# A change to a kernel

A Trainium2 kernel in raw Bass. Each change is traced through the code before it is run; then its result is given, and at the end why.

## The kernel

This version passes the check below. Parts that the changes do not touch are left out, as marked.

~~~python
from contextlib import ExitStack
import numpy as np
from concourse import mybir
F32 = mybir.dt.float32
F16 = mybir.dt.float16
ALU = mybir.AluOpType
ACT = mybir.ActivationFunctionType
AX = mybir.AxisListType.X
P = 128
C = 192
CB = C - P
SEQ = 16
NT = 8
TOK = NT * P
HALF = TOK // 2
# ... lines 16 to 19 left out
E = 8
HID = 288
NCH = E * HID // P
# ... lines 23 to 26 left out
WS = 16.0
# ... lines 28 to 30 left out
K_ID = 0
# ... lines 32 to 36 left out
K_N = K_TRI + E * E
C_QB0, C_B1, C_LN1WA, C_LN1WB, C_LN1BA, C_LN1BB, C_LN2WA, C_LN2WB, C_LN2BA, C_LN2BB, C_DECA, C_DECB, \
    C_FIRA, C_FIRB, C_BA, C_QB1 = 0, 5, 23, 24, 25, 26, 27, 28, 29, 30, 31, 32, 33, 34, 35, 36
C_N = 41
# ... lines 41 to 45 left out
    LATE[_name] = _at
    _at += _width
LATE_N = _at
EARLY = {"qkv0": 0, "out0": 3 * C, "router": 4 * C}
EARLY_N = 4 * C + E
FULL_N = 6 * C + 3 * C + 3 * C
# ... lines 52 to 66 stand in the diff
        self.latest, self.count, self.total = {}, {}, 0
    def add(self, name, bank=None, by=None, at=None, counted=True):
        if bank is None:
            bank = self.total % 8
        self.bank[name] = bank
        self.before[name] = self.latest.get(bank)
        self.latest[bank] = name
        by = by or f"bank_free{bank}"
        self.count[by] = at or self.count.get(by, 0) + 1
        self.release[name] = (by, self.count[by])
        if counted:
            self.total += 1
            self.done[name] = self.total
def plan_fills():
# ... lines 81 to 85 left out
        for pr in pairs:
# ... lines 87 to 100 left out
    def attention(a):
        for step, hf in ATTENTION_ORDER:
# ... lines 103 to 115 left out
            elif step in ("values0", "values1"):
                for g in range(4):
                    f.add(("va", a, hf, int(step[-1]), g), by="v_dve_ready" if g % 2 == 0 else "v_act_ready")
                f.add(("vb", a, hf, int(step[-1])), by="v_act_ready")
            else:
                for i in range(4 if step in ("st", "ot") else 2):
                    f.add((step, a, hf, i), by={"st": "st_ready", "pt": "pt_ready", "ot": "os_ready"}.get(step))
    attention(0)
    for u in range(UNITS + 1):
        if u < UNITS:
            for n, _, _ in unit_chunks(u):
                f.add(("h", n), bank=n % 4, by="gelu_ready")
            if u == 0:
# ... lines 129 to 134 stand in the diff
            if u == 2:
                for hf in range(2):
                    f.add(("ct", hf), bank=4 + hf, by="ct_ready")
# ... lines 138 to 146 stand in the diff
    kvr(("k", 0), ("v", 0))
    norm("mix1", (2, 3))
    kvr(("k", 1))
    for b in range(3):
        for i in range(2):
            f.add(("gap", b, i), by="gap_read")
        if b == 0:
            kvr(("k", 2))
        for i in range(3):
            f.add(("over", b, i), by="ew_ready")
# ... lines 157 to 162 left out
    for pr in range(4):
# ... lines 164 to 169 left out
    for pr in range(2):
# ... lines 171 to 173 left out
    for pr in range(2):
        f.add(("kv", 0, pr))
    for pr in range(2):
        f.add(("r", 1, pr), by="tanh_ready")
    for pr in range(2):
# ... lines 179 to 190 left out
def build(nc, tok_x, tok_w, tok_wh, tok_g, tok_bt, tok_b, early, moe1, moe2, moe_b2, late, full, cols, rows, consts,
          out):
    f = plan_fills()
    with ExitStack() as ctx:
        def sb(name, shape, dt=F32):
            return ctx.enter_context(nc.sbuf_tensor(name, shape, dt))
        def sem(name):
            return ctx.enter_context(nc.semaphore(name))
        H = sb("H", [P, NT, C])
        K = sb("K", [P, K_N])
        col = sb("col", [P, C_N])
# ... lines 202 to 226 left out
        b2s = sb("b2s", [E, C])
        T_WORDS = 6144
        T = sb("T", [P, T_WORDS])
        BW = HALF + 1
        RW = 3 * BW
        R = sb("R", [P, 14 * RW])
        Q = sb("Q", [P, 6144])
        PS = ctx.enter_context(nc.psum_tensor("PS", [P, 8, 512], F32))
        def bank(name):
            return PS[:, f.bank[name], :]
        Z = T[:, 0:NT * C].rearrange("p (t n) -> p t n", t=NT)
# ... lines 238 to 255 left out
        m1a = R[:, 16384:16384 + M1].bitcast(F16).rearrange("p (l n) -> p l n", l=2)
        m1b = R[:, 16384 + M1:16384 + 2 * M1].bitcast(F16).rearrange("p (l n) -> p l n", l=2)
        m2 = sb("m2", [P, 2, NCH * C], F16)
# ... lines 259 to 266 left out
        O_hi = Q[:, 5376:5888].bitcast(F16).rearrange("p (t k n) -> p t k n", t=4, k=2)
        O_lo = Q[:, 5888:6144].bitcast(F16).rearrange("p (t n) -> p t n", t=4)
        smx = sb("smx", [P, 2, 3, 2 * NH])
        ranks = [v.rearrange("p (l t e f) -> p l t e f", l=2, t=NT, e=E) for v in (Q[:, 5120:6144], R[:, 20480:21504])]
        ge = [Q[:, 512 * i:512 * i + 512] for i in range(3)]
# ... lines 272 to 277 stand in the diff
        sy_bl = Q[:, 1280:1536].bitcast(F16)
        sy_hi = (sy_ah[:, 0:HALF], sy_bh, sy_ah[:, HALF:TOK])
        sy_lo = (sy_al[:, 0:HALF], sy_bl, sy_al[:, HALF:TOK])
        kfr = [Q[:, 1536 + 512 * i:2048 + 512 * i] for i in range(2)]
        kfs = [R[:, 512 * i:512 + 512 * i] for i in range(2)]
        kfh = Q[:, 3072:4608].bitcast(F16).rearrange("p (m n) -> p m n", m=6)
        kfl = Q[:, 4608:6144].bitcast(F16).rearrange("p (m n) -> p m n", m=6)
        kfh = (kfh, R[:, 8192:9728].bitcast(F16).rearrange("p (m n) -> p m n", m=6))
        kfl = (kfl, R[:, 9728:11264].bitcast(F16).rearrange("p (m n) -> p m n", m=6))
        tr_ = R[:, 2048:2048 + 4 * 2 * C].rearrange("p (r n) -> p r n", r=4)
# ... lines 288 to 301 left out
        loaded = {n: sem("in_" + n) for n in ("consts", "cols", "tokg", "early", "moe", "late", "full", "b2")}
# ... lines 303 to 307 left out
        psum_filled = sem("psum_filled")
        bank_free = [sem(f"bank_free{i}") for i in range(8)]
# ... lines 310 to 326 left out
        wlo = sem("wlo")
# ... lines 328 to 335 left out
        p_ready = sem("p_ready")
        pt_ready = sem("pt_ready")
        os_ready = sem("os_ready")
        ot_ready = sem("ot_ready")
        gate_ready = sem("gate_ready")
# ... lines 341 to 346 stand in the diff
        prod_ready = sem("prod_ready")
        re_ready = sem("re_ready")
        M_ready = sem("M_ready")
        ev_ready = sem("ev_ready")
        ew_ready = sem("ew_ready")
# ... lines 352 to 357 left out
        sq_ready = sem("sq_ready")
        kf_ready = sem("kf_ready")
        tanh_ready = sem("tanh_ready")
        ce_ready = sem("ce_ready")
        hw_ready = sem("hw_ready")
# ... lines 363 to 369 stand in the diff
        moe_pieces = []
        for a in range(0, M1, 576):
            moe_pieces.append((raw_m1a[:, a:a + 576], m1a[:, 0, a:a + 576], m1a[:, 1, a:a + 576], WS))
        for a in range(0, M1, 576):
            moe_pieces.append((raw_m1b[:, a:a + 576], m1b[:, 0, a:a + 576], m1b[:, 1, a:a + 576], WS))
# ... lines 375 to 383 stand in the diff
            late_pieces.append((raw_lb[:, a:b], late_b[:, 0, a:b], late_b[:, 1, a:b], WS))
        FW = 6 * C
        for a, b, s in ((0, 576, WS), (576, FW, WS), (FW, FW + 576, 1.0), (FW + 576, FULL_N, WS)):
            late_pieces.append((raw_f[:, a:b], fullp[:, 0, a:b], fullp[:, 1, a:b], s))
        NM, NL, N1 = len(moe_pieces), len(late_pieces), 2 * M1 // 576
        @block.sync
        def _(sp):
            sp.dma_start(K[:], consts).then_inc(loaded["consts"], 16)
            sp.dma_start(gbt[:, 0:32], tok_g).then_inc(loaded["tokg"], 16)
            sp.dma_start(gbt[:, 32:64], tok_bt).then_inc(loaded["tokg"], 16)
            sp.dma_start(tok_in[0], tok_x[0]).then_inc(x_in[0], 16)
            for k in (3, 0, 4, 1):
                sp.dma_start(raw_w[:, k], tok_w[:, k]).then_inc(tokw_in[k], 16)
            sp.dma_start(tok_in[1], tok_x[1]).then_inc(x_in[1], 16)
            for k in (5, 2):
                sp.dma_start(raw_w[:, k], tok_w[:, k]).then_inc(tokw_in[k], 16)
            sp.dma_start(raw_wh, tok_wh).then_inc(tokw_in[6], 16)
            sp.dma_start(tokb[:], tok_b).then_inc(loaded["cols"], 16)
            sp.dma_start(col[:], cols).then_inc(loaded["cols"], 16)
            sp.dma_start(rowr[:], rows).then_inc(loaded["cols"], 16)
            sp.dma_start(tok_in[2], tok_x[2]).then_inc(x_in[2], 16)
            sp.dma_start(raw_early, early).then_inc(loaded["early"], 16)
            sp.dma_start(b2s[:], moe_b2).then_inc(loaded["b2"], 16)
            for t in range(3, NT):
                sp.wait_ge(tokn_ready, t - 2)
                sp.dma_start(tok_in[t % 3], tok_x[t]).then_inc(x_in[t % 3], 16)
            sp.wait_ge(tokw_ready, 1)
            sp.wait_ge(act_step, 2)
            sp.wait_ge(folded, 3)
            sp.wait_ge(bank_free[f.bank["beta"]], f.release["beta"][1])
# ... lines 414 to 422 stand in the diff
                sp.dma_start(out[:, 2 * pr:2 * pr + 2, :], H[:, 2 * pr:2 * pr + 2, :]).then_inc(out_done, 16)
            sp.wait_ge(out_done, 4 * 16)
        @block.gpsimd
        def _(pool):
            nc.gpsimd.memset(mhalf[:], -0.5)
# ... lines 428 to 432 left out
            def one_over_std(n, t, w=1):
                pool.wait_ge(var_ready, n + 1)
                nc.gpsimd.tensor_scalar(ve[:, t:t + w], mv[:, t:t + w, 1], EPS, None, ALU.add).then_inc(pool_step, 1)
                steps[0] += 1
                pool.wait_ge(pool_step, steps[0])
                nc.gpsimd.tensor_tensor(rstd[:, t:t + w], ve[:, t:t + w], mhalf[:, 0:w], ALU.pow).then_inc(rstd_ready, 1)
            def low_part(n, raw, hi, lo):
                pool.wait_ge(whi, n + 1)
                nc.gpsimd.tensor_tensor(lo, raw, hi, ALU.subtract).then_inc(wlo, 1)
# ... lines 442 to 470 left out
            for t in range(4, NT):
                one_over_std(n, t)
                n += 1
            for i, (raw, hi, lo, _) in enumerate(moe_pieces):
                if i == 11:
                    for t in (0, 2):
                        one_over_std(n, t, 2)
                        n += 1
                low_part(i, raw, hi, lo)
            for t in (4, 6):
                one_over_std(n, t, 2)
# ... lines 482 to 496 stand in the diff
                                        ALU.mult).then_inc(ev_ready, 1)
            def denominator(b):
                pool.wait_ge(ew_ready, 3 * b + 3)
                pool.wait_ge(state_ready, b + 1)
                ef, eb = start(Mf, b), start(Mb, b, 1)
# ... lines 502 to 515 left out
        def _(act):
            hn = [0]
            def filled(name):
                act.wait_ge(psum_filled, f.done[name])
            def x_high(phase, pairs_=range(4)):
                for pr in pairs_:
                    name = ("x", phase, pr)
                    filled(name)
                    nc.scalar.activation(X_hi[:, 2 * pr:2 * pr + 2],
                                         bank(name).rearrange("p (t k n) -> p t k n", t=2, k=2),
                                         ACT.Copy).then_inc(hi_ready, 1)
                    hn[0] += 1
            def tok_norm(t):
                act.wait_ge(nbias_ready, t + 1)
                x, n, s_, b = tok_in[t % 3], tx_n[t % 2], rstd[:, t:t + 1], nbias[:, t % 2:t % 2 + 1]
                nc.scalar.activation(n[:, 0:FEAT], x, ACT.Identity, scale=s_, bias=b).then_inc(tokn_ready, 1)
            act.wait_ge(loaded["tokg"], 32)
# ... lines 533 to 542 left out
            nc.scalar.activation(wf[:, 6], raw_wh[:, 0], ACT.Copy, scale=gbt[:, 30:31]).then_inc(act_step, 1)
            nc.scalar.activation(wf[:, 7], raw_wh[:, 1], ACT.Copy, scale=gbt[:, 31:32]).then_inc(act_step, 1)
            tok_norm(1)
            for t in range(NT):
                for i in range(2):
# ... lines 548 to 551 left out
                    nc.scalar.activation(tx_f[t % 2][:, 4 * i:4 * i + 4, :], bank(name), ACT.Copy).then_inc(
# ... lines 553 to 555 left out
                if t == 0:
                    act.wait_ge(loaded["cols"], 48)
                    nc.scalar.activation(col16[:], col[:], ACT.Copy, scale=WS).then_inc(cols_ready, 1)
                    act.wait_ge(loaded["consts"], 16)
                    nc.scalar.activation(id16[:], K[:, K_ID:K_ID + P], ACT.Copy).then_inc(cols_ready, 1)
                    act.wait_ge(const_ready, 1)
                    for a, b, s_ in ((R_OUT, C, WS * WS), (R_RT, E, WS), (R_PJ, C, WS * WS), (R_GT, E, WS)):
                        nc.scalar.activation(row2[0:1, a:a + b], rowr[:, a:a + b], ACT.Copy,
                                             scale=s_).then_inc(cols_ready, 1)
                if t in (1, 2):
                    act.wait_ge(loaded["early"], 16)
                    w = (early_a, early_b)[t - 1]
                    nc.scalar.activation(w[:, 0, :], raw_early[:, t - 1], ACT.Copy, scale=WS).then_inc(wearly, 1)
                if t in (4, 6):
                    x_high("attn0", (t // 2 - 2,))
            def high_part(raw, hi, lo, scale):
                nc.scalar.activation(hi, raw, ACT.Copy, scale=scale).then_inc(act_step, 1)
                ast[0] += 1
                nc.scalar.activation(raw, raw, ACT.Copy, scale=scale).then_inc(whi, 1)
            ast = [2]
            def x_high_affine(phase, pairs_):
                for pr in pairs_:
                    act.wait_ge(xf_ready, xf[0] + 1)
                    xf[0] += 1
                    nc.scalar.activation(X_hi[:, 2 * pr:2 * pr + 2], xt_f[phase][:, pr], ACT.Copy).then_inc(hi_ready, 1)
                    hn[0] += 1
            xf = [0]
            def attention(a, before, spare=lambda step: None):
                cb = C_QB0 if a == 0 else C_QB1
                def values(hf, hl):
                    for g in (1, 3):
                        name = ("va", a, hf, hl, g)
                        filled(name)
                        nc.scalar.activation(VA[:, hl, 8 * g:8 * g + 8, :],
                                             bank(name).bitcast(F16).rearrange("p (s n) -> p s n", s=8),
                                             ACT.Copy).then_inc(v_act_ready, 1)
                    name = ("vb", a, hf, hl)
                    filled(name)
                    nc.scalar.activation(VB[:, hl], bank(name).bitcast(F16).rearrange("p (s n) -> p s n", s=16),
                                         ACT.Copy).then_inc(v_act_ready, 1)
                for step, hf in ATTENTION_ORDER:
                    if (step, hf) in before:
                        before[step, hf]()
                    if step == "qkv":
# ... lines 600 to 602 left out
                        for i, (s, o, m) in enumerate(SLOTS):
                            name = ("qkv", a, hf, s)
                            filled(name)
                            nc.scalar.activation(pairs[s][0:m, 0, :], bank(name)[0:m], ACT.Identity,
                                                 bias=col16[0:m, cb + i:cb + i + 1]).then_inc(hi_ready, 1)
# ... lines 608 to 614 left out
                    elif step == "pt":
                        for pr in range(2):
                            name = (step, a, hf, pr)
                            filled(name)
                            nc.scalar.activation(PT[:, 0, pr], bank(name)[:, 0:3 * P].rearrange("p (k n) -> p k n", k=3),
                                                 ACT.Copy).then_inc(hi_ready, 1)
                            hn[0] += 1
                    elif step == "ot":
                        for pr in range(2):
                            act.wait_ge(os_ready, 4 * (2 * a + hf) + 2 * pr + 2)
                            ts = slice(2 * pr, 2 * pr + 2)
                            nc.scalar.activation(O_hi[:, ts, 0], OS[:, ts, 0], ACT.Copy).then_inc(act_step, 1)
                            ast[0] += 1
                            nc.scalar.activation(O_hi[0:CB, ts, 1], OS[0:CB, ts, 1], ACT.Copy).then_inc(hi_ready, 1)
# ... lines 629 to 634 left out
            def moe_high(step):
                for _ in range(spare_pieces.get(step, 0)):
                    if mp[0] < NM:
                        if mp[0] in (0, N1):
                            act.wait_ge(loaded["moe"], 16 if mp[0] == 0 else 32)
# ... lines 640 to 642 left out
            lp = [0]
            def late_high():
                if lp[0] < NL:
                    if lp[0] == 0:
                        act.wait_ge(loaded["late"], 16)
                    if lp[0] == 2 * len(late_cuts):
                        act.wait_ge(loaded["full"], 16)
                    high_part(*late_pieces[lp[0]])
                    lp[0] += 1
            for u in range(UNITS):
                for n, c, slot in unit_chunks(u):
                    filled(("h", n))
                    if n >= 3:
                        act.wait_ge(hp_ready, n - 2)
                    b = col[:, C_B1 + c:C_B1 + c + 1]
                    nc.scalar.activation(ge[n % 3], bank(("h", n)), ACT.Gelu, bias=b,
                                         scale=1.0 / WS).then_inc(act_step, 1)
                    ast[0] += 1
                    if u >= 2:
                        filled(("y", u - 2, 1))
                    nc.scalar.activation(hgh[slot], bank(("h", n)), ACT.Gelu, bias=b,
                                         scale=1.0 / WS).then_inc(gelu_ready, 1)
                if u == 0:
                    x_high("moe", (2, 3))
                    act.wait_ge(gmax_ready, 1)
                    nc.scalar.activation(gat[:, 1], gat[:, 1], ACT.Exp).then_inc(exp_ready, 1)
                if u == 3:
                    for hf in range(2):
                        name = ("ct", hf)
# ... lines 672 to 684 stand in the diff
                    dst, fn, sc = {"k": (rK, ACT.Copy, 1 / WS), "v": (rV, ACT.Copy, 1 / WS),
                                   "r": (rT, ACT.Tanh, 0.5 / WS)}[n]
                    filled(name)
                    nc.scalar.activation(start(dst, block), bank(name), fn, scale=sc).then_inc(kvr_ready, 1)
            def decays(b):
                dec = C_DECB if b == 1 else C_DECA
                for i, (e1, e2) in enumerate(((start(E1f, b), start(E2f, b)), (start(E1b, b), start(E2b, b)))):
                    name = ("gap", b, i)
                    filled(name)
                    nc.scalar.activation(e2, bank(name), ACT.Relu, bias=col[:, dec:dec + 1]).then_inc(act_step, 1)
                    ast[0] += 1
                    nc.scalar.activation(e1, bank(name), ACT.Relu, bias=ndec[:, b % 2:b % 2 + 1],
                                         scale=-1.0).then_inc(gap_read, 1)
                    act.wait_ge(act_step, ast[0])
                    nc.scalar.activation(e2, e2, ACT.Exp, scale=-1.0).then_inc(re_ready, 1)
                    act.wait_ge(gap_read, 2 * b + i + 1)
                    nc.scalar.activation(e1, e1, ACT.Exp, scale=-1.0).then_inc(re_ready, 1)
            def weights(b):
                fir = C_FIRB if b == 1 else C_FIRA
                for i, e in enumerate((start(Mf, b), start(Mb, b, 1), start(rK, b))):
# ... lines 705 to 707 left out
                    nc.scalar.activation(e, bank(name), ACT.Exp, bias=u).then_inc(ew_ready, 1)
            def sy_high(b):
                act.wait_ge(sy_ready, 2 * b + 1)
                nc.scalar.activation(sy_hi[b], start(E1b, b), ACT.Copy).then_inc(hi_ready, 1)
# ... lines 712 to 726 left out
            def ffn_high(hf):
                for m in range(6):
# ... lines 729 to 732 left out
                    nc.scalar.activation(kfr[m % 2], bank(("kf", hf, m)), ACT.Relu, scale=1 / WS).then_inc(relu_ready, 1)
# ... lines 734 to 736 left out
            def receptance(hf):
                for pr in range(2):
                    name = ("r", hf, pr)
                    filled(name)
                    nc.scalar.activation(tr_[:, 2 * hf + pr], bank(name)[:, 0:2 * C], ACT.Tanh,
                                         scale=0.5 / WS).then_inc(tanh_ready, 1)
# ... lines 743 to 750 left out
            def gated(hf):
# ... lines 752 to 754 left out
                nc.scalar.activation(ceF[:, sl], bank(name), ACT.Copy).then_inc(ce_ready, 1)
                nc.scalar.activation(cstack[0:E, sl], bank(name)[0:E], ACT.Copy).then_inc(act_step, 1)
                nc.scalar.activation(cstack[64:64 + E, sl], bank(name)[0:E], ACT.Copy).then_inc(hi_ready, 1)
                ast[0] += 1
                act.wait_ge(hw_ready, 2 * hf + 1)
                nc.scalar.activation(hw_hi[:, sl], hwF, ACT.Copy).then_inc(hi_ready, 1)
# ... lines 761 to 767 left out
        def _(dve):
# ... lines 769 to 776 left out
            def filled(name):
                dve.wait_ge(psum_filled, f.done[name])
            def released(name):
                dve.wait_ge(bank_free[f.bank[name]], f.release[name][1])
# ... lines 781 to 785 left out
            dve.wait_ge(loaded["consts"], 16)
# ... lines 787 to 797 left out
            def tok_out(t):
                name = ("tok", t)
                filled(name)
                V.tensor_tensor(H[:, t], bank(name)[:, 0:C], tokb[:], ALU.add).then_inc(bank_free[f.bank[name]], 1)
                dve.wait_ge(bank_free[f.bank[name]], f.release[name][1])
            tok_stats(0)
            dve.wait_ge(loaded["tokg"], 32)
# ... lines 805 to 893 left out
            def attention(a, after_pair):
# ... lines 895 to 956 left out
                def outputs_low(hf):
# ... lines 958 to 963 left out
                    for pr in range(2):
# ... lines 965 to 967 left out
                        V.tensor_tensor(O_hi[64:P, sl, 1], OS[0:CB, sl, 1], O_hi[0:CB, sl, 1],
                                        ALU.subtract).then_inc(ot_ready, 1)
                def project(hf):
                    for pr in range(2):
# ... lines 972 to 974 left out
                        V.scalar_tensor_tensor(H[:, t:t + 2],
                                               bank(name)[:, 0:2 * C].rearrange("p (t n) -> p t n", t=2),
                                               1.0 / (WS * WS), H[:, t:t + 2], ALU.mult,
                                               ALU.add).then_inc(bank_free[f.bank[name]], 1)
# ... lines 979 to 1026 left out
            def gate_logits(name, tiles):
# ... lines 1028 to 1031 left out
                V.tensor_scalar(g[:, 0], lg, 1.0 / WS, None, ALU.mult).then_inc(bank_free[f.bank[name]], 1)
# ... lines 1033 to 1035 left out
                V.tensor_tensor(g[:, 1], g[:, 0], gsum[:, 0, tiles][:, :, None].broadcast_to(small),
                                ALU.subtract).then_inc(gmax_ready, 1)
# ... lines 1038 to 1060 left out
            for t in range(NT):
# ... lines 1062 to 1065 left out
                if t == 0:
                    filled("beta")
                    dve.wait_ge(loaded["cols"], 48)
                    V.tensor_tensor(tokb[:], tokb[:], bank("beta")[:, 0:C], ALU.add).then_inc(bank_free[f.bank["beta"]], 1)
                    released("beta")
                if t == 2:
                    dve.wait_ge(cols_ready, 6)
                    for a, b, s in ((R_OUT, C, WS * WS), (R_RT, E, WS), (R_PJ, C, WS * WS), (R_GT, E, WS)):
                        V.scalar_tensor_tensor(row2[32:33, a:a + b], rowr[:, a:a + b], s, row2[0:1, a:a + b], ALU.mult,
                                               ALU.subtract).then_inc(cols_ready, 1)
                if t in (4, 5):
                    w = (early_a, early_b)[t - 4]
                    dve.wait_ge(wearly, t - 3)
                    V.scalar_tensor_tensor(w[:, 1], raw_early[:, t - 4], WS, w[:, 0], ALU.mult,
                                           ALU.subtract).then_inc(early_low, 1)
# ... lines 1081 to 1083 left out
                if t >= 2:
                    ln_norm(t - 2, H, seen[t - 2], t - 2)
            tok_out(NT - 1)
            seen[NT - 1] = ln_stats(NT - 1, H)
            ln_norm(NT - 2, H, seen[NT - 2], NT - 2)
            x_low("attn0", (2,))
            ln_norm(NT - 1, H, seen[NT - 1], NT - 1)
            xc[0] = NT
            attention(0, lambda pr: None)
            norm_tiles(H, tiles=range(4, 8))
# ... lines 1094 to 1099 stand in the diff
                    x_affine_low("mix1", (0, 1))
                if u < UNITS:
                    for n, _, slot in unit_chunks(u):
                        dve.wait_ge(gelu_ready, n + 1)
                        V.tensor_tensor(hgl[slot], ge[n % 3], hgh[slot], ALU.subtract).then_inc(hp_ready, 1)
                if u == 1:
                    gates(slice(0, NT), False)
                    V.tensor_scalar(gat[:, 5], gat[:, 4], 1.0 / WS, None, ALU.mult).then_inc(gate_ready, 1)
                    dve.wait_ge(gate_ready, 1)
                if u:
                    hf, e = divmod(u - 1, E)
                    for pr in range(2):
                        name = ("y", u - 1, pr)
                        filled(name)
                        if e:
                            released(("y", u - 2, pr))
                        for j in range(2):
                            t = 4 * hf + 2 * pr + j
# ... lines 1118 to 1133 stand in the diff
                    V.tensor_scalar(ndec[:], col[:, C_DECA:C_DECB + 1], -1.0, None, ALU.mult)
                    V.tensor_scalar(negid[:], K[:, K_ID:K_ID + P], -1.0, None, ALU.mult)
                    for b in range(3):
                        w = start(rW0, b)
                        link(V.tensor_scalar(w, w, deca[b], None, ALU.add))
# ... lines 1139 to 1141 left out
                if u == UNITS - 1:
# ... lines 1143 to 1190 left out
            def outputs(b):
                dve.wait_ge(kvr_ready, KVR_ORDER.index(("r", b)) + 1)
                name = ("num", b)
                filled(name)
                V.scalar_tensor_tensor(start(Af, b), start(rT, b), 1.0, bank(name), ALU.add,
                                       ALU.mult).then_inc(bank_free[f.bank[name]], 1)
                released(name)
                name = ("den", b)
                filled(name)
                V.reciprocal(start(E2b, b), bank(name)).then_inc(bank_free[f.bank[name]], 1)
                released(name)
# ... lines 1202 to 1207 stand in the diff
                if t % 2 == 0:
                    name = ("wo", t // 2)
                    filled(name)
                    V.scalar_tensor_tensor(Z[:, t:t + 2], bank(name)[:, 0:2 * C].rearrange("p (t n) -> p t n", t=2),
                                           0.5 / WS, Z[:, t:t + 2], ALU.mult, ALU.add).then_inc(
                                               bank_free[f.bank[name]], 1)
                    released(name)
            norm_tiles(Z, wo_out, range(0, 4))
# ... lines 1216 to 1220 left out
            def ffn_low(hf):
                for m in range(6):
# ... lines 1223 to 1229 left out
                    V.tensor_tensor(kfl[hf][:, m], kfs[m % 2], kfh[hf][:, m], ALU.subtract).then_inc(kf_ready, 1)
            def ffn_out(hf):
                for pr in range(2):
# ... lines 1233 to 1236 left out
                    V.scalar_tensor_tensor(uu[:, pr], tr_[:, 2 * hf + pr], 1.0, bank(name)[:, 0:2 * C], ALU.add,
                                           ALU.mult).then_inc(bank_free[f.bank[name]], 1)
# ... lines 1239 to 1248 left out
            def gates_by_rank(hf):
# ... lines 1250 to 1252 left out
                V.tensor_copy(crep1[:, tiles].rearrange("p t (r e) -> p t r e", e=E),
                              gat[:, 5, tiles][:, :, None, :].broadcast_to([P, 4, 16, E])).then_inc(gate_ready, 1)
            def gated(hf):
# ... lines 1256 to 1258 left out
                V.tensor_tensor(cstack[32:32 + E, sl], bank(name)[0:E], cstack[0:E, sl],
                                ALU.subtract).then_inc(bank_free[f.bank[name]], 1)
# ... lines 1261 to 1268 left out
                V.tensor_tensor(hw_lo[:, sl], hwF, hw_hi[:, sl], ALU.subtract).then_inc(hw_ready, 1)
# ... lines 1270 to 1274 left out
        def _(pe):
            T_ = nc.tensor
            def free(name):
                if f.before[name]:
                    by, count = f.release[f.before[name]]
                    pe.wait_ge(readers[by], count)
            def mm(o, w, x, start, stop):
                return T_.matmul(o, w, x, start=start, stop=stop, skip_group_check=True)
            ident = K[:, K_ID:K_ID + P]
            pe.wait_ge(loaded["consts"], 16)
            pe.wait_ge(loaded["tokg"], 32)
# ... lines 1286 to 1294 left out
            def tok_turn(t):
                pe.wait_ge(tokn_ready, t + 1)
                for i in range(2):
# ... lines 1298 to 1302 left out
                    last.then_inc(psum_filled, 1)
            def tok_product(t):
# ... lines 1305 to 1314 left out
                last.then_inc(psum_filled, 1)
            xc = [0]
            def turn(phase, pairs_=range(4)):
                for pr in pairs_:
# ... lines 1319 to 1329 left out
                    last.then_inc(psum_filled, 1)
            def by_rows(o, wa, wb, col0, m, hf, more=()):
                xa, xb = X_hi[:, 4 * hf:4 * hf + 4, 0], X_hi[:, 4 * hf:4 * hf + 4, 1]
                xl = X_lo[:, 4 * hf:4 * hf + 4]
                s = slice(col0, col0 + m)
                mm(o, wa[:, 0, s], xa, True, False)
                mm(o, wa[:, 0, s], xl, False, False)
                mm(o, wa[:, 1, s], xa, False, False)
                mm(o, wb[:, 0, s], xb, False, False)
                for w, x in more:
                    mm(o, w, x, False, False)
                return mm(o, wb[:, 1, s], xb, False, True)
# ... lines 1342 to 1349 left out
            def attention(a, x_pairs, before):
# ... lines 1351 to 1369 left out
                def scores(hf):
# ... lines 1371 to 1375 left out
                    for pr in range(2):
# ... lines 1377 to 1400 left out
                        last.then_inc(psum_filled, 1)
                def values(hf, hl):
                    pe.wait_ge(bd_ready, 3 * (2 * a + hf) + 3)
                    for g in range(4):
# ... lines 1405 to 1409 left out
                        last.then_inc(psum_filled, 1)
# ... lines 1411 to 1418 left out
                    last.then_inc(psum_filled, 1)
                def turn_scores(hf):
                    for pr in range(2):
# ... lines 1422 to 1426 left out
                        last.then_inc(psum_filled, 1)
                def turn_probabilities(hf):
                    for pr in range(2):
# ... lines 1430 to 1435 left out
                        last.then_inc(psum_filled, 1)
                def outputs(hf):
# ... lines 1438 to 1441 left out
                    for pr in range(2):
# ... lines 1443 to 1455 left out
                        for s in range(8):
# ... lines 1457 to 1461 left out
                            for k, r in ((0, slice(0, CB)), (1, slice(CB, P))):
                                last = mm(ob[k][0:CB, 0, ol], VB[r, 1, i], PT[r, 0, pr, 2, ql], False, True)
                                if s == 7:
                                    last.then_inc(psum_filled, 1)
                def project(hf):
                    c1 = EARLY["out0"] if a == 0 else LATE["proj"]
                    for pr in range(2):
# ... lines 1469 to 1475 left out
                        last.then_inc(psum_filled, 1)
# ... lines 1477 to 1493 left out
            def router(name, tiles, wa, wb, at, bias):
# ... lines 1495 to 1498 left out
                last.then_inc(psum_filled, 1)
            beta((3, 0, 4))
            for t in range(NT + 1):
                if t < NT:
                    tok_turn(t)
                if t == 0:
                    beta((1, 5, 2, 6, 7)).then_inc(psum_filled, 1)
# ... lines 1506 to 1513 left out
            pe.wait_ge(wlo, N1)
            for u in range(UNITS + 1):
                if u < UNITS:
                    for n, c, _ in unit_chunks(u):
                        free(("h", n))
                        by_rows(bank(("h", n)), m1a, m1b, P * c, P, u // E).then_inc(psum_filled, 1)
                if u == 0:
# ... lines 1521 to 1548 stand in the diff
                            name = ("ct", hf)
                            free(name)
                            for i in range(4):
                                last = T_.transpose(bank(name)[0:E, P * i:P * i + P], gat[:, 4, 4 * hf + i], ident)
# ... lines 1553 to 1568 stand in the diff
                    c0 = LATE["kvr"] + C * "kvr".index(n)
                    free(name)
                    if block == 1:
                        for hf in range(2):
                            last = by_rows(bank(name)[64 * hf:64 * hf + 64], late_a, late_b, c0 + P, CB, hf)
                    else:
                        last = by_rows(bank(name), late_a, late_b, c0, P, block // 2)
                    last.then_inc(psum_filled, 1)
# ... lines 1577 to 1581 left out
            def added(name, *terms):
# ... lines 1583 to 1585 left out
                last.then_inc(psum_filled, 1)
# ... lines 1587 to 1599 left out
            kvr(("r", 0), ("r", 1), ("r", 2))
            for b in range(3):
                pe.wait_ge(prod_ready, b + 1)
                pe.wait_ge(num_ready, b + 1)
                added(("num", b), (ident, start(Af, b)), (ident, start(rV, b)), (ident, start(Ab, b, 1)))
# ... lines 1605 to 1610 stand in the diff
                pe.wait_ge(sy_ready, 4 + 2 * (pr // 2))
                for j in range(2):
                    t = 2 * pr + j
                    o = bank(name)[:, C * j:C * j + C]
                    x = slice(P * t, P * t + P)
                    mm(o, sy_ah[:, x], late_a[:, 0, c0], j == 0, False)
                    mm(o, sy_al[:, x], late_a[:, 0, c0], False, False)
                    mm(o, sy_ah[:, x], late_a[:, 1, c0], False, False)
# ... lines 1619 to 1626 left out
                last.then_inc(psum_filled, 1)
            def ffn_keys(hf):
                for m in range(6):
# ... lines 1630 to 1633 left out
                    by_rows(bank(name), late_a, late_b, LATE["kf"] + P * m, P, hf).then_inc(psum_filled, 1)
            def receptance(hf):
                for pr in range(2):
# ... lines 1637 to 1642 left out
                    last.then_inc(psum_filled, 1)
            def ffn_values(hf):
                for pr in range(2):
# ... lines 1646 to 1657 left out
                    last.then_inc(psum_filled, 1)
# ... lines 1659 to 1667 left out
            def gated(hf):
# ... lines 1669 to 1673 left out
                last.then_inc(psum_filled, 1)
                name = ("la", hf)
                free(name)
                by_rows(bank(name), late_a, late_b, LATE["la"], P, hf).then_inc(psum_filled, 1)
# ... lines 1678 to 1714 left out
def kernel(**inputs):
# ... lines 1716 to 1759 left out
    late = two([g["L1_attn_Wk_a"].T, g["L1_attn_Wv_a"].T, g["L1_attn_Wr_a"].T, g["L1_attn_Wo_a"].T, g["L1_attn_Wk_f"].T,
# ... lines 1761 to 1776 left out
    for name, a in (("tok_x", tok_x), ("tok_w", tok_w), ("tok_wh", tok_wh), ("tok_g", tok_g), ("tok_bt", tok_bt),
# ... lines 1778 to 1782 left out
        args.append(nc.dram_tensor(name, a.shape, F32, kind="ExternalInput").ap())
    args.append(nc.dram_tensor("out", (P, NT, C), F32, kind="ExternalOutput").ap())
# ... lines 1785 to 1787 left out
~~~

## The check

Each version is built for the chip and then run in the instruction-level simulator with its race detector on. The run must end, and the outputs must be finite and agree with the reference within bounds. A version can fail by a data race, a semaphore race, a deadlock, NaN or inf, wrong values, a read of memory that it has not written, or a refusal by the build. The simulator fills memory that was never written with NaN and refuses most reads of bytes that still belong to an earlier tile. The race detector takes semaphore waits and drains, with what follows from them, as order. Queue order serves between TensorE's matmuls and transposes, except in the row-tile case below; on another engine it does not order a compute instruction's write after an earlier compute instruction's read, whatever the distance. It also counts as data races, when nothing orders them, two engines on one PSUM bank and 32-partition quadrant, reads included; two matmuls from different row tiles of one tiling mode into one bank and quadrant; and two Pool instructions in which different Q7 cores both read or both write the same 16 partitions, the cores being counted from each operand's start partition. A wait on an engine's compute instruction covers its earlier compute instructions. Most reads of SBUF or PSUM bytes last written under another tensor's name are refused, padding included.

## Change 1, to the kernel above

~~~diff
--- before.py
+++ after.py
@@ -52,15 +52,8 @@
 SLOTS = (("QA", 0, P), ("KA", P, P), ("VA", 2 * P, P), ("KVB", 3 * P, P), ("QB", 4 * P, CB))
 UNITS = 2 * E
 def unit_chunks(u):
-    e = u % E
-    n = 2 * u + u // 4
-    chunks = []
-    if e % 4 == 0:
-        chunks.append((n, 2 * E + e // 4, 4 + u // 4 % 2))
-        n += 1
-    else:
-        n += 1
-    return chunks + [(n + i, 2 * e + i, (2 * u + i) % 4) for i in range(2)]
+    return [(2 * u + i, 2 * (u % E) + i, (2 * u + i) % 4) for i in range(2)]
+LEFT = {4: 0, 7: 1, 10: 2, 13: 3}
 class Fills:
     def __init__(self):
         self.bank, self.before, self.done, self.release = {}, {}, {}, {}
@@ -129,6 +122,9 @@
                 f.add(("x", "moe", 2), bank=4, by="x_ready", at=7)
                 f.add(("x", "moe", 3), bank=5, by="x_ready", at=8)
                 f.add("router0", bank=6)
+            if u in LEFT:
+                f.add(("hl", LEFT[u]), bank=5 + 2 * (u % 2), by="left_gelu")
+                f.add(("g", LEFT[u]), bank=4 + 2 * (u % 2))
         if u:
             for pr in range(2):
                 f.add(("y", u - 1, pr), bank=4 + 2 * ((u - 1) % 2) + pr)
@@ -138,9 +134,9 @@
             if u == UNITS - 1:
                 for pr in range(2):
                     f.add(("x", "mix1", pr), bank=pr, by="xf_ready")
-            if u % E == 0:
+            if u - 2 in LEFT:
                 for pr in range(2):
-                    f.add(("b2", 2 * (u // E - 1) + pr), bank=4 + 2 * (u % 2) + pr)
+                    f.add(("z", LEFT[u - 2], pr), bank=4 + 2 * (u % 2) + pr)
     def kvr(*names):
         for name in names:
             f.add(name, by="kvr_ready")
@@ -272,6 +268,10 @@
         hgh = [Q[:, 1536 + 512 * i:1792 + 512 * i].bitcast(F16) for i in range(6)]
         hgl = [Q[:, 1792 + 512 * i:2048 + 512 * i].bitcast(F16) for i in range(6)]
         ctT = Q[0:E, 4608:5632]
+        sel = T[0:E, 4608:4864].rearrange("p (a n) -> p a n", a=2)
+        glf = [R[:, 512 * i:512 * i + 512] for i in range(2)]
+        glh = [R[:, 1024 + 256 * i:1280 + 256 * i].bitcast(F16) for i in range(2)]
+        gll = [R[:, 1536 + 256 * i:1792 + 256 * i].bitcast(F16) for i in range(2)]
         sy_ah = Q[:, 0:512].bitcast(F16)
         sy_al = Q[:, 512:1024].bitcast(F16)
         sy_bh = Q[:, 1024:1280].bitcast(F16)
@@ -341,6 +341,10 @@
         ct_ready = sem("ct_ready")
         gelu_ready = sem("gelu_ready")
         hp_ready = sem("hp_ready")
+        left_gelu = sem("left_gelu")
+        left_high = sem("left_high")
+        left_low = sem("left_low")
+        sel_ready = sem("sel_ready")
         kvr_ready = sem("kvr_ready")
         mx_ready = sem("mx_ready")
         gap_read = sem("gap_read")
@@ -363,7 +367,7 @@
         h_ready = sem("h_ready")
         readers = {"tokx_ready": tokx_ready, "x_ready": x_ready, "xf_ready": xf_ready, "qkv_ready": qkv_ready,
                    "st_ready": st_ready, "v_dve_ready": v_dve_ready, "v_act_ready": v_act_ready, "pt_ready": pt_ready,
-                   "os_ready": os_ready, "ct_ready": ct_ready, "gelu_ready": gelu_ready,
+                   "os_ready": os_ready, "ct_ready": ct_ready, "gelu_ready": gelu_ready, "left_gelu": left_gelu,
                    "kvr_ready": kvr_ready, "gap_read": gap_read, "ew_ready": ew_ready, "relu_ready": relu_ready, "tanh_ready": tanh_ready, "hw_ready": hw_ready}
         readers.update({f"bank_free{i}": bank_free[i] for i in range(8)})
         block = ctx.enter_context(nc.Block())
@@ -375,9 +379,10 @@
         for a in range(0, NCH * C, 576):
             moe_pieces.append((raw_m2[:, a:a + 576], m2[:, 0, a:a + 576], m2[:, 1, a:a + 576], WS))
         late_pieces = []
-        raw_la = T[:, 0:LATE_N]
-        raw_lb = T[:, LATE_N:2 * LATE_N]
-        raw_f = T[:, 0:FULL_N]
+        RAW = 8208
+        raw_la = R[:, RAW:RAW + LATE_N]
+        raw_lb = R[:, RAW + LATE_N:RAW + 2 * LATE_N]
+        raw_f = R[:, RAW + 2 * LATE_N:RAW + 2 * LATE_N + FULL_N]
         late_cuts = [(a, min(a + 576, LATE_N)) for a in range(0, LATE_N, 576)]
         for a, b in late_cuts:
             late_pieces.append((raw_la[:, a:b], late_a[:, 0, a:b], late_a[:, 1, a:b], WS))
@@ -414,9 +419,8 @@
             sp.dma_start(T[:, 0:2 * M1], moe1).then_inc(loaded["moe"], 16)
             sp.wait_ge(wlo, N1)
             sp.dma_start(raw_m2, moe2).then_inc(loaded["moe"], 16)
-            sp.wait_ge(wlo, NM)
-            sp.dma_start(T[:, 0:2 * LATE_N], late).then_inc(loaded["late"], 16)
-            sp.wait_ge(wlo, NM + 2 * len(late_cuts))
+            sp.wait_ge(psum_filled, f.done["ot", 0, 1, 3])
+            sp.dma_start(R[:, RAW:RAW + 2 * LATE_N], late).then_inc(loaded["late"], 16)
             sp.dma_start(raw_f, full).then_inc(loaded["full"], 16)
             for pr in range(4):
                 sp.wait_ge(h_ready, pr + 1)
@@ -482,15 +486,18 @@
                 n += 1
             for i, (raw, hi, lo, _) in enumerate(late_pieces):
                 low_part(NM + i, raw, hi, lo)
+                if 7 <= i < 11:
+                    t = 2 * (i % 2 == 0)
+                    one_over_std(n, t, 2)
+                    n += 1
             pool.wait_ge(wlo, NM + NL)
             nc.gpsimd.tensor_copy(fullp[64:64 + E, 0, FW + 576:FULL_N],
                                   fullp[64:64 + E, 1, FW + 576:FULL_N]).then_inc(wlo, 1)
             pool.wait_ge(wlo, NM + NL + 1)
-            for hf in range(2):
-                for _ in ("H", "Z"):
-                    for t in (4 * hf, 4 * hf + 2):
-                        one_over_std(n, t, 2)
-                        n += 1
+            for _ in ("H", "Z"):
+                for t in (4, 6):
+                    one_over_std(n, t, 2)
+                    n += 1
             def weighted(b):
                 pool.wait_ge(re_ready, 4 * b + 4)
                 nc.gpsimd.tensor_tensor(EV[:, HALF * b:HALF * b + HALF], start(E2b, b), start(rV, b),
@@ -672,13 +679,24 @@
                         filled(name)
                         nc.scalar.activation(ctT[:, HALF * hf:HALF * (hf + 1)], bank(name)[0:E],
                                              ACT.Copy).then_inc(ct_ready, 1)
+                if u in LEFT:
+                    n = LEFT[u]
+                    filled(("hl", n))
+                    if n >= 2:
+                        act.wait_ge(left_low, n - 1)
+                    c = C_B1 + 2 * E + n % 2
+                    nc.scalar.activation(glf[n % 2], bank(("hl", n)), ACT.Gelu, bias=col[:, c:c + 1],
+                                         scale=1.0 / WS).then_inc(left_gelu, 1)
+                if u - 1 in LEFT:
+                    n = LEFT[u - 1]
+                    act.wait_ge(bank_free[f.bank["g", n]], f.release["g", n][1])
+                    if n >= 2:
+                        filled(("z", n - 2, 1))
+                    nc.scalar.activation(glh[n % 2], glf[n % 2], ACT.Copy).then_inc(left_high, 1)
                 if u > 1:
-                    late_high()
                     late_high()
                 if u == UNITS - 1:
                     x_high_affine("mix1", (0, 1))
-            while lp[0] < NL:
-                late_high()
             def kvr(*names):
                 for name in names:
                     n, block = name
@@ -1094,6 +1112,8 @@
             x_low("moe", (2, 3))
             dve.wait_ge(loaded["b2"], 16)
             link(V.tensor_scalar(b2s[:], b2s[:], WS, None, ALU.mult))
+            V.tensor_copy(sel.rearrange("p a (k r) -> p (a k) r", r=32),
+                          K[0:E, K_ID:K_ID + E][:, :, None].broadcast_to([E, E, 32])).then_inc(sel_ready, 1)
             gate_logits("router0", slice(0, NT))
             for u in range(UNITS + 1):
                 if u == UNITS:
@@ -1118,16 +1138,32 @@
                             ins = V.scalar_tensor_tensor(H[:, t], bank(name)[:, C * j:C * j + C], gat[:, 5, t, e:e + 1],
                                                          H[:, t], ALU.mult, ALU.add)
                         ins.then_inc(bank_free[f.bank[name]], 1)
-                    if e == E - 1:
+                    if u - 2 in LEFT:
+                        n = LEFT[u - 2]
                         for pr in range(2):
-                            name = ("b2", 2 * hf + pr)
+                            name = ("z", n, pr)
                             filled(name)
-                            released(("y", u - 1, pr))
-                            t = 4 * hf + 2 * pr
+                            released(("y", min(u, E * (n // 2 + 1)) - 1, pr))
+                            t = 4 * (n // 2) + 2 * pr
                             V.scalar_tensor_tensor(H[:, t:t + 2],
                                                    bank(name)[:, 0:2 * C].rearrange("p (t n) -> p t n", t=2), 1.0 / WS,
                                                    H[:, t:t + 2], ALU.mult, ALU.add).then_inc(bank_free[f.bank[name]], 1)
                             released(name)
+                if u == UNITS:
+                    for pr in range(2):
+                        released(("y", u - 1, pr))
+                if u in LEFT:
+                    n = LEFT[u]
+                    filled(("g", n))
+                    dve.wait_ge(left_gelu, n + 1)
+                    V.tensor_tensor(glf[n % 2], glf[n % 2], bank(("g", n)), ALU.mult).then_inc(
+                        bank_free[f.bank["g", n]], 1)
+                if u - 1 in LEFT:
+                    n = LEFT[u - 1]
+                    dve.wait_ge(left_high, n + 1)
+                    if n >= 2:
+                        filled(("z", n - 2, 1))
+                    V.tensor_tensor(gll[n % 2], glf[n % 2], glh[n % 2], ALU.subtract).then_inc(left_low, 1)
                 if u == E:
                     link(V.tensor_scalar(col[:, C_DECA:C_FIRB + 1], col[:, C_DECA:C_FIRB + 1], 1.0 / SEQ, None, ALU.mult))
                     link(V.memset(rW0[:], 0.0))
@@ -1202,6 +1238,7 @@
                 V.tensor_tensor(start(E1b, b), start(Af, b), start(E2b, b), ALU.mult).then_inc(sy_ready, 1)
                 next_high()
                 V.tensor_tensor(sy_lo[b], start(E1b, b), sy_hi[b], ALU.subtract).then_inc(sy_ready, 1)
+            dve.wait_ge(wlo, NM + NL + 1)
             for step, b in RECURRENCE_ORDER:
                 {"maxima": maxima, "states": states, "sums": sums, "outputs": outputs}[step](b)
             def wo_out(t):
@@ -1521,28 +1558,51 @@
                     turn("moe", (2, 3))
                     pe.wait_ge(x_ready, 8)
                     router("router0", range(NT), early_a, early_b, EARLY["router"], R_RT)
+                if u in LEFT:
+                    n = LEFT[u]
+                    name = ("hl", n)
+                    free(name)
+                    by_rows(bank(name), m1a, m1b, P * (2 * E + n % 2), P, n // 2).then_inc(psum_filled, 1)
+                    name = ("g", n)
+                    free(name)
+                    pe.wait_ge(ct_ready, 2)
+                    pe.wait_ge(sel_ready, 1)
+                    mm(bank(name), sel[:, n % 2], ctT[:, HALF * (n // 2):HALF * (n // 2 + 1)], True,
+                       True).then_inc(psum_filled, 1)
                 if u:
                     v = u - 1
-                    q = v // 4
-                    r = slice(32 * (v % 4), 32 * (v % 4) + 32)
-                    terms = [(r, 4 + q % 2, 2 * E + q % 2)] + [(slice(0, P), s_, c) for n, c, s_ in unit_chunks(v)[-2:]]
-                    pe.wait_ge(hp_ready, unit_chunks(v)[-1][0] + 1)
+                    pe.wait_ge(hp_ready, 2 * v + 2)
                     if v == 0:
                         pe.wait_ge(wlo, NM)
-                    free(("y", v, 0))
-                    free(("y", v, 1))
-                    for part in (terms[0:1], terms[1:3]):
+                    for pr in range(2):
+                        free(("y", v, pr))
+                        for j in range(2):
+                            o = bank(("y", v, pr))[:, C * j:C * j + C]
+                            x = slice(P * (2 * pr + j), P * (2 * pr + j) + P)
+                            for n, c, slot in unit_chunks(v):
+                                w = slice(C * c, C * c + C)
+                                mm(o, hgh[slot][:, x], m2[:, 0, w], j == 0 and n % 2 == 0, False)
+                                mm(o, hgl[slot][:, x], m2[:, 0, w], False, False)
+                                last = mm(o, hgh[slot][:, x], m2[:, 1, w], False, n % 2 == 1)
+                        last.then_inc(psum_filled, 1)
+                    if u - 2 in LEFT:
+                        n = LEFT[u - 2]
+                        pe.wait_ge(left_low, n + 1)
+                        w = slice(C * (2 * E + n % 2), C * (2 * E + n % 2) + C)
                         for pr in range(2):
+                            name = ("z", n, pr)
+                            free(name)
                             for j in range(2):
-                                o = bank(("y", v, pr))[:, C * j:C * j + C]
-                                x = slice(P * (2 * pr + j), P * (2 * pr + j) + P)
-                                for rows_, slot, c in part:
-                                    w = slice(C * c, C * c + C)
-                                    mm(o, hgh[slot][rows_, x], m2[rows_, 0, w], c >= 2 * E and j == 0, False)
-                                    mm(o, hgl[slot][rows_, x], m2[rows_, 0, w], False, False)
-                                    last = mm(o, hgh[slot][rows_, x], m2[rows_, 1, w], False, c == terms[2][2])
-                            if len(part) == 2:
-                                last.then_inc(psum_filled, 1)
+                                t = 2 * pr + j
+                                o = bank(name)[:, C * j:C * j + C]
+                                x = slice(P * t, P * t + P)
+                                mm(o, glh[n % 2][:, x], m2[:, 0, w], j == 0, False)
+                                mm(o, gll[n % 2][:, x], m2[:, 0, w], False, False)
+                                last = mm(o, glh[n % 2][:, x], m2[:, 1, w], False, n % 2 == 0)
+                            for j in range(2 * (n % 2)):
+                                t = 4 * (n // 2) + 2 * pr + j
+                                last = mm(bank(name)[:, C * j:C * j + C], ctT[:, P * t:P * t + P], b2s[:], False, True)
+                            last.then_inc(psum_filled, 1)
                     if u == 2:
                         pe.wait_ge(gate_ready, 1)
                         for hf in range(2):
@@ -1553,16 +1613,7 @@
                             last.then_inc(psum_filled, 1)
                     if u == UNITS - 1:
                         turn("mix1", (0, 1))
-                    if u % E == 0:
-                        pe.wait_ge(ct_ready, 2)
-                        for pr in range(2):
-                            name = ("b2", 2 * (u // E - 1) + pr)
-                            free(name)
-                            for j in range(2):
-                                t = 2 * name[1] + j
-                                last = mm(bank(name)[:, C * j:C * j + C], ctT[:, P * t:P * t + P], b2s[:], True, True)
-                            last.then_inc(psum_filled, 1)
-            pe.wait_ge(wlo, NM + NL + 1)
+            pe.wait_ge(wlo, NM + 2)
             def kvr(*names):
                 for name in names:
                     n, block = name
@@ -1605,6 +1656,7 @@
                 pe.wait_ge(den_ready, b + 1)
                 added(("den", b), (ident, start(Bf, b)), (ident, start(Bb, b, 1)), (ident, start(rK, b)))
             c0 = slice(LATE["wo"], LATE["wo"] + C)
+            pe.wait_ge(wlo, NM + NL + 1)
             for pr in range(4):
                 name = ("wo", pr)
                 free(name)
~~~

### Trace

1. Hunks in order.
 - `unit_chunks` gives two chunks a unit; `LEFT = {4:0, 7:1, 10:2, 13:3}` is new.
 - `plan_fills` adds `hl` on bank 5+2(u%2) by `left_gelu` and `g` on 4+2(u%2), and replaces `b2` by `z`.
 - New views: `sel` in T[0:E, 4608:4864]; `glf`, `glh`, `gll` in R[0:2048].
 - Four new semaphores; `readers` gains `left_gelu`.
 - Raw late weights move from T to R[8208...].
 - The sync DMAs wait on `psum_filled` instead of `wlo`.
 - Pool reorders `one_over_std`.
 - ScalarE adds left Gelu and copy, runs one `late_high` a unit and loses the closing while loop.
 - VectorE adds `sel`, the gate product, `gll`, the `z` adds and a `wlo` wait before the recurrence.
 - TensorE adds `hl`, `g`, `z` and moves its `wlo` waits.

2. Chunk algebra. NCH = 8·288/128 = 18. Units use chunks 2e and 2e+1, so 0..15; chunks 16 and 17 are the leftovers, each holding four experts' 32-row tails. `sel[:, a]` maps expert 4a+k to rows 32k..32k+31: `sel.rearrange("p a (k r) -> p (a k) r", r=32)` is [8, 8, 32], filled from the identity broadcast. The `g` product is K=8, M=128, N=512: row 32k+r receives ctT[4a+k, token]. That is the right gate.

3. Scale of the leftover. `glf` = gelu(h/WS) × ct. ctT comes from `gat[:, 4]`, while the y adds use `gat[:, 5]` = `gat[:, 4]`/WS. `z` is added with 1/WS against m2 scaled by WS and b2s scaled by WS. Both terms of `z` agree.

4. Bank order. At u=4: `hl0` bank 5, `g0` bank 4, then y(3) on 4+2(3%2)=6,7. Before `hl0`, bank 5 was last y(2,1); before `g0`, bank 4 was y(2,0). After u=4, y(4) at u=5 takes 4,5 and `free` waits for `hl0` by `left_gelu` 1 and `g0` by bank_free4. At u=6, y(5) goes on 6,7, then z(0) on 4+0=4,5 after y(4). At u=7: `hl1` bank 7, `g1` bank 6, y(6) on 4,5. u=9: y(8) on 4,5, z(1) on 6,7 after y(7). u=10, 13, 12 and 15 repeat with the same parity. z(3) at u=15 is on 6,7 and y(14) on 4,5; y(15) at u=16 is on 6,7.

5. Fill numbering against TensorE issue. The plan at u: h, x/router, `hl`, `g`, then y, ct, x mix1, `z`. TensorE issues y, then `z`, then ct (u==2) and `turn("mix1")` (u==15). At u=15 `u - 2 = 13` is in LEFT. Does the different order matter, since `done` is a count of `psum_filled`? The plan adds ("x","mix1",0..1) before ("z",3,0..1), while the code issues `z` before the mix1 turn. By plan done(x mix1,0)=N+1, (x,1)=N+2, z(3,0)=N+3, z(3,1)=N+4; by issue the increments are z, z, x, x.

6. Does `x_high_affine` read by `filled`? The printed lines use `act.wait_ge(xf_ready...)`, which VectorE raises in omitted norm or affine lines at u == UNITS-1. Those wait for x mix1's fill at N+1, which the z(3,0) fill satisfies. The omitted VectorE lines between `released` and `x_affine_low` decide this. The mix1 x fill sits in banks 0,1, and its source H must be normalised. The turn for mix1 pairs (0,1) covers tiles 0..3.

7. The plan is partly hidden: the diff context shows `if u == 2: ct`, then lines 132-133, then `if u == UNITS - 1: ... x mix1`, then `if u - 2 in LEFT`. In the old code, `b2` at u=8 and u=16 never shared a unit with mix1 at u=15, so the order was harmless. Now both fall in u=15 because LEFT holds 13.

8. The consumer side at u=15. VectorE, at u=15: y(14) adds, then z(3,0): `filled(name)` waits for N+3, which by issue is the fill of x mix1 pair 0. TensorE reaches it after z; does the mix1 turn wait on something VectorE does only after z? `turn` waits on normalised tiles 0..3. Their Z norm on VectorE is in the omitted lines; the block at `if u == UNITS - 1:` (line 1142) comes after the z block in the same iteration. VectorE blocks at `filled(("z", 3, 0))` until count N+3.

9. Is the mix1 turn's input available without the u=15 VectorE block? x pairs 0,1 hold tiles 0..3, finished after u=8 plus z(1) at u=9, so the normalisation may be spread over units 9 to 14. The Pool change places four `one_over_std` of width 2 at late pieces i=7..10, with `t = 2 * (i % 2 == 0)`: i=7→t=0, 8→2, 9→0, 10→2. These serve H and Z of tiles 0..3. `late_high` starts at u=2, so piece i comes at u=i+2: pieces 7..10 at u=9..12. The norms of tiles 0..3 are therefore meant for units near 9..12, before u=15. The turn then has its inputs and no cycle follows from the printed lines.

10. If so, VectorE passes z(3,0) at N+3, after x pair 0, which is later than the real fill: safe. z(3,1) likewise. The reader of x mix1 pair 0 waits N+1, met by z(3,0) alone, before the transposes write bank 0. That reader, in the line 1142 block or at `xf_ready`, runs on VectorE, behind the z block in u=15. VectorE has by then waited for z(3,1) at N+4, which is the real x pair 1. Both turns are complete, so the early number is covered by the later wait on the same engine.

11. ScalarE at u=15: `x_high_affine` waits `xf_ready`, downstream of VectorE. `filled(("z", 1, 1))` at u=14 is normal. Another count user is `free` for banks 0,1; this uses releases, not fills. The numbering closes.

12. Late count. LATE_N is kvr 576 + wo 192 + kf 768 + the rest. NL = 2·cuts + 4; FULL_N = 2304. Units u=2..15 give 14 calls. T held 2·LATE_N ≤ 6144, so LATE_N ≤ 3072. R needs 8208+2·LATE_N+2304 ≤ 14·1539 = 21546, so LATE_N ≤ 5517: it fits. With 5 cuts NL=14, exactly 14 calls (LATE_N in 2305..2880). The widths kvr 576, wo 192, kf 768, recept 192, proj 192, qkv 576, la and router, about 2.6k, agree. End near 8208+5300+2304 ≈ 15.8k, below m1a at 16384.

13. R users under the loads. The attention 0 buffers in R must be finished: the sync waits for ("ot",0,1,3), so the value buffers are consumed. `glf` in R[0:1024] is written first at u=4. Z is in T[:, 0:1536], raw moe in T[:, 0:2·M1]; M1 = 2304, so `sel` at 4608 starts where moe1 ends. Does raw_m2 (3456 words) reach it? Moe1 sits below; `wlo` N1 waits suggest raw_m2 overlaps T[0:3456]. The earlier token buffers in T precede; `sel` is written after attention.

14. Cross-engine access to `glf`. VectorE multiplies after `left_gelu` n+1; ScalarE copies after g's release; gll waits `left_high`. Gelu n=2 into glf[0] waits left_low 1. glh reuse waits z(n-2,1). VectorE reads glf in gll its own product: `left_high` follows from g's release. Closed. PSUM: hl on bank 5, g on 4 are separate; glf product before y reuse.

15. H adds. At u=6 z(0) updates H after y(5) adds to the same tiles: `released(("y", min(6,8)-1, pr))` = y(5). At u=7 y(6) has `released(("y",5,pr))`; z's own `released` covers it. At u=9, z(1): min(9,8)-1 = 7, tiles 0..3, while y(8) is in tiles 4..7. At u=8, e=7 no longer ends with a release, but u=9 supplies y(7). For e=0 at u=9 no y wait is needed. u=12: min(12,16)-1=11.

16. TensorE `wlo` waits. `kvr` now waits NM+2 only, before late kvr columns 0..575. Late pieces are ordered raw_la cuts first, then raw_lb: piece 0 is la[0:576], piece 1 is la[576:1152], while lb[0:576] is piece 5 unless the loop appends a pair per cut. The diff shows `for a, b in late_cuts:` with la append, then the kernel has line `late_pieces.append((raw_lb...` inside the same indentation. The hunk ends right before that line, and the la append sits in the hunk's last context line, directly followed by lb in the same loop. Pieces 0 and 1 are then la and lb of cut 0, so NM+2 covers kvr.

17. The recurrence overwrites R under raw pieces: VectorE waits `wlo` NM+NL+1 before it, but ScalarE's first `kvr` call writes `start(rK, 0)` and `start(rV, 0)` in R with no such wait. Their fills wait on `wlo` only for NM+2. R is 14 slots of 1539: slots 5.33 on to 10.3 hold raw data, while Pool may still be reading pieces 12, 13. Which slots rK, rV and rT use is left out; RAW = 8208 above five slots (7695) plus 513 = one BW suggests a boundary chosen for them. rW0 is memset at u=E, also inside R while the loads are live, so the layout must already separate such names.

18. Weighing. Gates, scales, banks and counts close. The riskiest access is ScalarE's kvr write into R beside raw pieces, with the slot map unseen; the deliberate offset favours separation. The forecast is a pass, with a data race as the residue.

Verdict before the run: it passes the check (chance of passing: 66 in 100).

### Result

The version passed the check. It also gave the right result on a Trainium2 chip.

## Why change 1 passed

A near version failed with a data race:

~~~text
RaceCondition: Single-core race (core 0)
READ(H) without proper synchronization with prior op WRITE(H) which is DVE instruction #438, but this READ is only synchronized with DVE instructions through #433.
Prior Instruction I-1862 : DVE TensorScalarPtr wait:S[bank_free4]>=14 out=[dt.float32@H_set+768:[[1536, 128], [1, 192]]] in=[dt.float32@PS_set+3072:[[4096, 128], [1, 192]], dt.float32@gat_set+359:[[384, 128], [1, 1]], dt.float32@H_set+768:[[1536, 128], [1, 192]]] op0=AluOpType.mult reverse0=False op1=AluOpType.add reverse1=False apply_transpose=False is_tensor_scalar_addr=False is_scalar_tensor_tensor=True is_tensor_tensor_scan=False negate_second_output=False 
[cut]
~~~

From that version to this one:

~~~diff
--- before.py
+++ after.py
@@ -1150,4 +1150,7 @@
                                                    H[:, t:t + 2], ALU.mult, ALU.add).then_inc(bank_free[f.bank[name]], 1)
                             released(name)
+                if u == UNITS:
+                    for pr in range(2):
+                        released(("y", u - 1, pr))
                 if u in LEFT:
                     n = LEFT[u]
~~~

The easiest place to break is the last expert product. The removed `b2` block ran `released(("y", u - 1, pr))` at u=8 and u=16. In the new code y(v) is normally waited for one unit later, by `released(("y", u - 2, pr))` under `if e`. For y(7), where e=0 at u=9, z(1) does it: min(9, 8) - 1 = 7. For y(15) there is no later unit, and 16 - 2 = 14 is not in `LEFT`. Only `if u == UNITS:` with `released(("y", u - 1, pr))` waits for y(15) on VectorE.

The near version lacks exactly those lines. Its message names the write of y(15, 0): H+768 is tile 4 (768/192), PS+3072 is bank 6 (3072/512), gat+359 is 5·64 + 4·8 + 7, so expert 7. Its wait `bank_free4>=14` is consistent with the release of y(14, 0). The reader is cut; likely it is VectorE's later work on H tiles 4..7.

The deciding rule: VectorE's queue order does not make a same-engine read after write safe. The Trainium skill's VectorE page says so, and the repair, which adds only VectorE waits on VectorE's own increments, agrees. The increment follows the j=1 add, and by the check's rule a wait on it covers the earlier j=0 add.

The trace in hindsight. The outcome was right, but no step decided the real risk. Step 15 checked the H adds through y(11) and correctly found y(7) covered at u=9, yet never reached u=16, where y(15) needs the added `released`. Step 7 slips on the page, not on the argument: the unit loop of the plan is not hidden there, since the printed lines and the diff show it whole, and old lines 132 and 133 (`if u:` and its loop for y) stand before `if u == 2:`, not after it. Step 16 opens with a wrong order of the late pieces and corrects it itself. Steps 5 to 10 soundly found that the plan numbers x mix1 before z(3) while TensorE issues z(3) first, and argued that the later waits cover it. Steps 6, 8, 9 and 10 rest on left-out VectorE lines, step 12 on guessed widths, step 13 on a left-out `M1`, step 17 on an unseen slot map. The pass settles these doubts for the simulator: the numbering, the late-weight region and the `kvr` writes into R raise no fault there. The correct chip run is one result, not proof of ordering.

To carry over. When a change removes a block that held the waits on an engine's own last writes, follow each accumulated tile to its final update and find the wait that covers it, the last loop trip included.
